# A change to a kernel

A Trainium2 kernel in raw Bass. Each change is traced through the code before it is run; then its result is given, and at the end why.

## The inputs

The reference program's inputs, by name, type and shape:

~~~text
x: float32 [2, 256, 128]
ctx_1024: float32 [2, 512, 128]
mask_BxSxS2_bk1: bool [2, 256, 512]
L0_attn_ln1_g: float32 [128]
L0_attn_ln1_b: float32 [128]
L0_attn_ln_g: float32 [128]
L0_attn_ln_b: float32 [128]
L0_attn_w1_w: float32 [128, 128]
L0_attn_w1_b: float32 [128]
L0_attn_v1_w: float32 [128, 128]
L0_attn_v1_b: float32 [128]
L0_attn_w2_w: float32 [128, 128]
L0_attn_w2_b: float32 [128]
L0_attn_conv_w: float32 [128, 1, 3]
L0_attn_dt_w: float32 [128, 128]
L0_attn_dt_b: float32 [128]
L0_attn_Bp_w: float32 [128, 16]
L0_attn_Bp_b: float32 [16]
L0_attn_Cp_w: float32 [128, 16]
L0_attn_Cp_b: float32 [16]
L0_attn_A_log: float32 [128, 16]
L0_attn_D_p: float32 [128]
L0_attn_ln2_g: float32 [128]
L0_attn_ln2_b: float32 [128]
L0_attn_ff1_w: float32 [128, 384]
L0_attn_ff1_b: float32 [384]
L0_attn_ff2_w: float32 [384, 128]
L0_attn_ff2_b: float32 [128]
L0_xattn_cos: float32 [512, 32]
L0_xattn_sin: float32 [512, 32]
L0_xattn_ln_lat_g: float32 [128]
L0_xattn_ln_lat_b: float32 [128]
L0_xattn_ln_ctx_g: float32 [128]
L0_xattn_ln_ctx_b: float32 [128]
L0_xattn_Wq: float32 [128, 1024]
L0_xattn_Wkv: float32 [128, 2048]
L0_xattn_Wo: float32 [1024, 128]
L0_xattn_bo: float32 [128]
L0_ffn_router_w: float32 [8, 128]
L0_ffn_expert_w1: float32 [8, 512, 128]
L0_ffn_expert_w2: float32 [8, 128, 512]
L1_attn_Wd_q_w: float32 [128, 64]
L1_attn_Wd_q_b: float32 [64]
L1_attn_Wu_q_w: float32 [64, 128]
L1_attn_Wu_q_b: float32 [128]
L1_attn_Wq_r_w: float32 [64, 128]
L1_attn_Wq_r_b: float32 [128]
L1_attn_Wk_r_w: float32 [128, 128]
L1_attn_Wk_r_b: float32 [128]
L1_attn_Wd_kv_w: float32 [128, 64]
L1_attn_Wd_kv_b: float32 [64]
L1_attn_Wu_k_w: float32 [64, 128]
L1_attn_Wu_k_b: float32 [128]
L1_attn_Wu_v_w: float32 [64, 128]
L1_attn_Wu_v_b: float32 [128]
L1_attn_Wo_w: float32 [128, 128]
L1_attn_Wo_b: float32 [128]
L1_xattn_Wq: float32 [128, 16, 8]
L1_xattn_bq: float32 [16, 8]
L1_xattn_Wk: float32 [128, 16, 8]
L1_xattn_bk: float32 [16, 8]
L1_xattn_Wv: float32 [128, 16, 8]
L1_xattn_bv: float32 [16, 8]
L1_xattn_Wo: float32 [16, 8, 128]
L1_xattn_bo: float32 [128]
L1_ffn_gate_w: float32 [32, 128]
L1_ffn_e_bias: float32 [32]
L1_ffn_up_w: float32 [32, 64, 128]
L1_ffn_down_w: float32 [32, 128, 64]
L1_ffn_shared_up_w: float32 [256, 128]
L1_ffn_shared_down_w: float32 [128, 256]
~~~

## The kernel

This version passes the check below. Parts that the changes do not touch are left out, as marked.

~~~python
from contextlib import ExitStack
import numpy as np
from concourse import mybir
P = 128
D = 128
B, T = 2, 256
N = B * T
NJ = N // P
CS = 512
NC_TILES = B * CS // P
STATE = 16
GD = P // STATE
NG = D // GD
H = 16
DH0 = 64
DH = 8
NPAIR = H // 2
HB = H // 2
NB = 2 * B
FF = 3
E0, F0 = 8, 512 // P
E1, I1 = 32, 64
C1 = E1 * I1 // P
SH = 256 // P
PARTS = 3
STACK = PARTS * PARTS * DH
EPS = 1e-5
CLIP = 11.0
BIG = 2.0 ** 100
FAR = 3.0e38
VEC = {}
# ... lines 32 to 38 left out
NVEC = sum(w for _, w in VEC.values())
ROWV = ("ln1_g", "ln1_b", "w2_b", "ff2_b", "bo0", "Wu_v_b", "Wo_b", "bv", "bo1")
NORMS = ("ln1", "ln", "ctx", "ln2", "post0", "lat", "post1", "post2", "post3", "post4", "post5")
def program(nc, a, out):
    f32, bf16, u8 = mybir.dt.float32, mybir.dt.bfloat16, mybir.dt.uint8
    ALU, ACT, AX = mybir.AluOpType, mybir.ActivationFunctionType, mybir.AxisListType
    ctx = ExitStack()
    with ctx:
        def sb(name, shape, dt=f32):
            return ctx.enter_context(nc.sbuf_tensor(name, shape, dt))
        def sem(name):
            return ctx.enter_context(nc.semaphore(name))
        def region(name, words):
            t = sb(name, [P, words])
            def take(at, shape, dt=f32):
                n = int(np.prod(shape[1:])) // {f32: 1, bf16: 2, u8: 4}[dt]
                piece = t[0:shape[0], at:at + n]
                names = "abcde"[:len(shape) - 1]
                piece = piece if dt == f32 else piece.bitcast(dt)
                if len(shape) == 2:
                    return piece
                return piece.rearrange(f"p ({' '.join(names)}) -> p {' '.join(names)}",
                                       **dict(zip(names[1:], shape[2:])))
            return take
# ... lines 63 to 69 left out
        w_a1 = sb("w_a1", [P, 2 * 64 + 3 * P])
        w_u1 = sb("w_u1", [P, 3, P])
        rope1 = sb("rope1", [P, 2, T])
        w_x1 = sb("w_x1", [P, 4, D])
# ... lines 74 to 77 left out
        sel = region("sel", 1024)
        sel_g = sel(0, [P, NG, P], bf16)
        sel_e = sel(0, [PARTS * E1, C1, P], bf16)
        attn_w = region("attn_w", 5 * 8 * P)
# ... lines 82 to 87 left out
        qs = late(0, [STACK + PARTS, H, N], bf16)
# ... lines 89 to 94 left out
        cmf = late(4096, [E1, 2, N])
        def v(name, i=0, rows=P):
            at = VEC[name][0] + i
            return vec[0:rows, at:at + 1]
        def rv4(name):
            return rowv[:, ROWV.index(name):ROWV.index(name) + 1, :].broadcast_to([P, NJ, D])
# ... lines 101 to 128 left out
        ctx_r = region("ctx_r", 3 * 1024)
        rope0 = ctx_r(0, [P, 2, CS])
        cxnT = ctx_r(1024, [P, B * CS])
        cx = ctx_r(2048, [P, NC_TILES, D])
        parts1 = {"qa": ctx_r(0, [P, PARTS, N], bf16), "ka": ctx_r(768, [P, PARTS, N], bf16),
                  "qx": ctx_r(0, [P, PARTS, N], bf16), "kx": ctx_r(1536, [P, PARTS, B * CS], bf16)}
        cxT = ctx_r(2048, [P, B * CS])
        kT0 = big1(0, [P, 2, B * CS])
        kt1 = big1(2048, [P, 2, CS])
        kt2 = big1(3072, [P, 2, CS])
        qT0 = big1(4096, [P, 2, N])
        ex = big1(5120, [P, 3, 1024])
# ... lines 141 to 153 left out
        ks = {"a": big2(0, [P, H, N], bf16), "x": big1(0, [P, H, B * CS], bf16)}
# ... lines 155 to 175 left out
        cmb = sb("cmb", [P, NJ, E1])
        hh = big2(0, [P, C1, N])
        hsh = big1(0, [P, SH, N])
        ps = ctx.enter_context(nc.psum_tensor("ps", [P, 8, 512], f32))
        LAST = {"a": "k", "x": "q"}
        scr = {k: nc.dram_tensor(f"parts_{k}", [PARTS, 1 if k[0] == LAST[k[1]] else PARTS, P, w],
                                 bf16, kind="Internal").ap()
               for k, w in (("qa", N), ("ka", N), ("qx", N), ("kx", B * CS))}
        ld = {k: sem(f"loaded_{k}") for k in (
            "x", "vec", "rowv", "ident", "mix", "sel", "cx", "cxT", "ff", "rope0", "x0", "e0", "a1",
            "x1", "mask", "e1", "ones_a", "ones_x")}
        norm_var = sem("norm_var")
        norm_rstd = sem("norm_rstd")
        norm_out = sem("norm_out")
        consts = sem("consts")
        dve_own, act_own, pool_own = sem("dve_own"), sem("act_own"), sem("pool_own")
        S = {k: sem(k) for k in (
# ... lines 193 to 203 left out
            "g1_ps", "g1_exp", "cmb_done", "cmbT_ps", "cms_done", "up1_ps", "relu_done", "cb_ps",
            "h1_done", "sq_even", "sq_odd", "y1_ps", "rope_signed", "ones")}
        for L in "ax":
            for k in ("q_parts", "k_parts", "q_scr", "k_scr", "stack0", "stack1", "smax_ps",
                      "redmax", "mT_ps", "nm_done", "nm_stack0", "nm_stack1", "s_ps", "e_exp", "e_used", "o_sb",
                      "oT_ps", "o_norm", "aT_ps", "aT_done", "y_ps"):
                S[f"{L}_{k}"] = sem(f"{L}_{k}")
        def normed_tiles(name, j=None):
            tiles = [NC_TILES if n == "ctx" else NJ for n in NORMS[:NORMS.index(name) + 1]]
            return sum(tiles) if j is None else sum(tiles[:-1]) + j + 1
        def own(eng, chain):
            count = [0]
            def link(ins):
                count[0] += 1
                ins.then_inc(chain, 1)
                eng.wait_ge(chain, count[0])
            return link
        ORDER = [4 * (s % 4) + s // 4 for s in range(NG)]
        KEYS = {"a": T, "x": CS}
        MT_BANK = (4, 7, 7, 7)
        AHEAD = {"a": 12, "x": 16}
        def row_steps(L):
            return 2 * HB * KEYS[L] // 512
        def row_bank(L, m):
            return 6 + m % 2 if m >= row_steps(L) + AHEAD[L] else m % 4
        def rows_beside(L, n):
            m = row_steps(L) + AHEAD[L] + 2 * n
            return [(i,) + divmod(i, row_steps(L)) for i in (m, m + 1) if i < NB * row_steps(L)]
        def last_rows(L, n):
            for _, k, i in rows_beside(L, n):
                if i == row_steps(L) - 1:
                    return [k]
            return []
        UP1 = (2, 3, 0, 1)
        def hidden(m):
            return hsh[:, m, :] if m < SH else hh[:, m - SH, :]
        block = ctx.enter_context(nc.Block())
        def stack(eng, L, which, b):
            dst, w = (qs, T) if which == "q" else (ks[L], KEYS[L])
            rows = scr[which + L].rearrange("x y (d h) t -> (x y d) h t", h=H)
            last = which == LAST[L]
            eng.wait_ge(S[f"{L}_{which}_scr"], 16 if last else 16 * PARTS)
            copies = PARTS if last else 1
            for i in range(copies):
                n = STACK // copies
                eng.dma_start(dst[i * n:(i + 1) * n, :, b * w:(b + 1) * w],
                              rows[:, :, b * w:(b + 1) * w]).then_inc(S[f"{L}_stack{b}"], 16)
        @block.sync
        def _(sp):
            sp.dma_start(x[:], a["x"]).then_inc(ld["x"], 16)
# ... lines 254 to 256 left out
            sp.dma_start(w_mix[:], a["w_mix"]).then_inc(ld["mix"], 16)
            sp.dma_start(sel_g[:], a["sel_g"]).then_inc(ld["sel"], 16)
            sp.dma_start(sel_y[:], a["sel_y"]).then_inc(ld["sel"], 16)
            sp.dma_start(cx[:], a["cx"]).then_inc(ld["cx"], 16)
            sp.dma_start(w_ff[:], a["w_ff"]).then_inc(ld["ff"], 16)
            sp.dma_start(w_x1[:], a["w_x1"]).then_inc(ld["x1"], 16)
            sp.dma_start(rope0[:], a["rope0"]).then_inc(ld["rope0"], 16)
            sp.dma_start(w_x0[:], a["w_x0"]).then_inc(ld["x0"], 16)
            sp.dma_start(neg_i[:], a["neg_i"]).then_inc(ld["mask"], 16)
            sp.dma_start(w_r0[:], a["w_r0"]).then_inc(ld["e0"], 16)
            sp.dma_start(w_up0[:], a["w_up0"]).then_inc(ld["e0"], 16)
            sp.dma_start(w_dn0[:], a["w_dn0"]).then_inc(ld["e0"], 16)
            sp.dma_start(w_a1[:], a["w_a1"]).then_inc(ld["a1"], 16)
            sp.dma_start(w_u1[:], a["w_u1"]).then_inc(ld["a1"], 16)
            sp.dma_start(rope1[:], a["rope1"]).then_inc(ld["a1"], 16)
            sp.dma_start(w_g1[:], a["w_g1"]).then_inc(ld["e1"], 16)
            sp.dma_start(w_sh[:], a["w_sh"]).then_inc(ld["e1"], 16)
            sp.dma_start(eb[:], a["eb"].partition_broadcast(P)).then_inc(ld["e1"], 16)
            def park(L, which):
                s = f"{L}_{which}"
                sp.wait_ge(S[f"{s}_parts"], 1)
                for i in range(1 if which == LAST[L] else PARTS):
                    sp.dma_start(scr[which + L][:, i].rearrange("p r t -> r p t"),
                                 parts1[which + L]).then_inc(S[f"{s}_scr"], 16)
            def spread_max(L):
                for k in range(NB):
                    b, h0 = k // 2, HB * (k % 2)
                    sp.wait_ge(S[f"{L}_nm_done"], k + 1)
                    for i in range(PARTS):
                        sp.dma_start(qs[STACK + i:STACK + i + 1, h0:h0 + HB, b * T:(b + 1) * T],
                                     nmp[:, k % 2, i, :]).then_inc(S[f"{L}_nm_stack{k % 2}"], 16)
            sp.wait_ge(S["cxnT_ps"], 2)
            sp.dma_start(cxT, a["cxT"]).then_inc(ld["cxT"], 16)
            sp.wait_ge(S["y0_ps"], 1)
            sp.dma_start(mq8, a["mq8"]).then_inc(ld["mask"], 16)
            sp.dma_start(mk8, a["mk8"]).then_inc(ld["mask"], 16)
            sp.dma_start(ks["a"][STACK:STACK + PARTS, :, :], a["ones"][:, :, 0:N]
                         ).then_inc(ld["ones_a"], 16)
            sp.dma_start(w_up1, a["w_up1"]).then_inc(ld["e1"], 16)
            sp.dma_start(w_dn1, a["w_dn1"]).then_inc(ld["e1"], 16)
            park("x", "k")
            sp.wait_ge(S["dn0_ps"], E0)
            sp.dma_start(ks["x"][STACK:STACK + PARTS, :, :], a["ones"]).then_inc(ld["ones_x"], 16)
            for b in range(B):
                stack(sp, "x", "k", b)
            park("a", "q")
            stack(sp, "a", "q", 0)
            park("a", "k")
            stack(sp, "a", "k", 0)
            spread_max("a")
            sp.wait_ge(S["a_s_ps"], B * (H // 4) * (T // P))
            park("x", "q")
            stack(sp, "x", "q", 0)
            spread_max("x")
            sp.wait_ge(S["x_s_ps"], B * (H // 4) * (CS // P))
            sp.dma_start(sel_e, a["sel_e"]).then_inc(ld["e1"], 16)
            sp.wait_ge(norm_out, normed_tiles(NORMS[-1]))
            sp.dma_start(out, normed[:]).then_inc(S["stored"], 16)
# ... lines 315 to 326 left out
            def root(name):
                k = NORMS.index(name)
                nt = NC_TILES if name == "ctx" else NJ
                pool.wait_ge(norm_var, k + 1)
                link(nc.gpsimd.tensor_scalar(vareps[:, 0:nt], meanvar[:, k, 0:nt, 1], EPS, None,
                                             ALU.add))
                nc.gpsimd.tensor_tensor(rstd[:, k, 0:nt], vareps[:, 0:nt], neghalf[:, 0:nt],
                                        ALU.pow).then_inc(norm_rstd, 1)
                pool.wait_ge(norm_rstd, k + 1)
# ... lines 336 to 353 left out
            def rotated0(c, b):
                n = B * c + b
                pool.wait_ge(S["k0_mul"], 2 * n + 2)
                if c >= 2:
                    pool.wait_ge(S["s0_ps"], 4 * (c - 1))
                nc.gpsimd.tensor_tensor(kT0[:, c % 2, b * CS:(b + 1) * CS], kt1[:, n % 2, :],
                                        kt2[:, n % 2, :], ALU.add).then_inc(S["k0_done"], 1)
# ... lines 361 to 402 left out
        def _(act):
            link = own(act, act_own)
            def to_cols(dst, bank, ready, done, scale=None, bias=None, n=1):
                act.wait_ge(S[ready], n)
                if scale is None:
                    nc.scalar.activation(dst, ps[:, bank, :], ACT.Copy).then_inc(S[done], 1)
                else:
                    nc.scalar.activation(dst, ps[:, bank, :], ACT.Identity, scale=scale,
                                         bias=bias).then_inc(S[done], 1)
# ... lines 412 to 442 left out
            for i in range(2):
                to_cols(cxnT[:, i * 512:(i + 1) * 512], 6 + i, "cxnT_ps", "cxnT_done",
                        v("ctx_g"), v("ctx_b"), i + 1)
            def evac0(c, kind):
                if kind == "q":
                    act.wait_ge(S["q0_ps"], c + 1)
# ... lines 449 to 488 left out
            for i in range(2):
                act.wait_ge(S["kx_ps"], i + 1)
                nc.scalar.activation(kxf[:, i * 512:(i + 1) * 512], ps[:, 4 + i, :], ACT.Identity,
                                     bias=v("bk")).then_inc(S["kx_done"], 1)
            to_cols(xT[:], 0, "xT_ps", "xT_done", n=4)
            act.wait_ge(S["r0_max"], 1)
# ... lines 495 to 505 left out
            nc.scalar.activation(latent, ps[:, 1, :], ACT.Identity, bias=v("Wd_b")
                                 ).then_inc(S["cdown_done"], 1)
            def attend(L):
                nk = KEYS[L] // P
                scale = 1.0 / float(np.sqrt(np.float32(H + 64 + 64))) if L == "a" else 1.0
                for n in range(B * (H // 4) * nk):
                    act.wait_ge(S[f"{L}_s_ps"], n + 1)
                    if n >= 3:
                        act.wait_ge(S[f"{L}_e_used"], n - 2)
                    nc.scalar.activation(ex1[:, n % 3, :].rearrange("p (r n) -> p r n", r=2),
                                         ps[:, 2 * (n % 2):2 * (n % 2) + 2, :], ACT.Exp, scale=scale
                                         ).then_inc(S[f"{L}_e_exp"], 1)
                act.wait_ge(S[f"{L}_aT_ps"], 1)
                nc.scalar.activation(aoT1[:], ps[:, 6, :], ACT.Copy).then_inc(S[f"{L}_aT_done"], 1)
            stack(act, "a", "q", 1)
            stack(act, "a", "k", 1)
            attend("a")
            to_cols(xT[:], 0, "xT_ps", "xT_done", n=6)
            stack(act, "x", "q", 1)
            attend("x")
            to_cols(xT[:], 0, "xT_ps", "xT_done", n=7)
            act.wait_ge(S["g1_ps"], 1)
            nc.scalar.activation(lg1[:, 0], ps[:, 1, 0:NJ * E1].rearrange("p (j e) -> p j e", j=NJ),
                                 ACT.Exp, scale=-1.0).then_inc(S["g1_exp"], 1)
            for m in range(SH + C1):
                act.wait_ge(S["up1_ps"], m + 1)
                if m >= 4 and m % 2:
# ... lines 533 to 540 left out
        def _(dve):
            link = own(dve, dve_own)
            def layernorm(name, src, dst, meanwhile=None):
                k = NORMS.index(name)
                nt = src.shape[1]
# ... lines 546 to 560 left out
            def split(src, parts, rest, done):
                link(nc.vector.tensor_copy(parts[0], src))
                link(nc.vector.tensor_tensor(rest, src, parts[0], ALU.subtract))
                link(nc.vector.tensor_copy(parts[1], rest))
                nc.vector.tensor_tensor(parts[2], rest, parts[1], ALU.subtract).then_inc(done, 1)
# ... lines 566 to 626 left out
            def rotary(c, b):
                n = B * c + b
                for i, dst in enumerate((kt1, kt2)):
                    dve.wait_ge(S["k0_ps"], 2 * n + i + 1)
                    if n >= 2:
                        dve.wait_ge(S["k0_done"], n - 1)
                    nc.vector.tensor_tensor(dst[:, n % 2, :], ps[:, 6 + i, :], rope0[:, i, :],
                                            ALU.mult).then_inc(S["k0_mul"], 1)
            for b in range(B):
                rotary(0, b)
            def add_and_norm(bank, ready, n, res, name, meanwhile=None):
                dve.wait_ge(S[ready], n)
                dve.wait_ge(S["res_ready"], res)
                link(nc.vector.tensor_tensor(flat(summed), ps[:, bank, :], flat(resid), ALU.add))
                layernorm(name, summed[:], x, meanwhile)
            add_and_norm(4, "ff2_ps", 1, 2, "post0", lambda: rotary(1, 0))
            def normed0(c, b):
                dve.wait_ge(S["o0_ps"], 2 * c + b + 1)
                dst = aoT[:, c, b * T:(b + 1) * T]
                link(nc.vector.reciprocal(dst, ps[:, 4 + b, T:2 * T]))
                nc.vector.tensor_tensor(dst, ps[:, 4 + b, 0:T], dst, ALU.mult
                                        ).then_inc(S["o0_norm"], 1)
# ... lines 649 to 687 left out
            for e in range(E0):
# ... lines 689 to 696 left out
                if e == 0:
                    dve.wait_ge(ld["mask"], 48)
                    nc.vector.tensor_scalar(mq[:], mq8[:], -BIG, None, ALU.mult
                                            ).then_inc(S["mask_done"], 1)
# ... lines 701 to 707 left out
            def values_of(L):
                return v1[L][:, :, 0:H * 2 * DH].rearrange("p j (h w) -> p j h w", h=H)[:, :, :, 0:DH]
            def rotated(i, banks, biases, dst, done):
                dve.wait_ge(S["qa_ps"], i + 1)
                cos = rope1[:, 0:1, :].broadcast_to([P, B, T])
# ... lines 713 to 718 left out
                link(nc.vector.scalar_tensor_tensor(dtmp[:, 2, :], ps[:, banks[0], :], v(biases[0]),
                                                    dtmp[:, 0, :], ALU.add, ALU.add))
                nc.vector.tensor_tensor(dst, dtmp[:, 2, :], dtmp[:, 1, :], ALU.add).then_inc(done, 1)
                dve.wait_ge(done, i + 1)
            dve.wait_ge(S["ones"], 1)
# ... lines 724 to 740 left out
            def row_max(L, m, k, i):
# ... lines 742 to 747 left out
                if L == "x":
                    nc.vector.tensor_tensor_reduce(ps[:, bank, :], ps[:, bank, :],
                                                   mq[:, 2 * b + q, :], 1.0, -FAR, ALU.add, ALU.max,
                                                   dst).then_inc(S[f"{L}_redmax"], 1)
                else:
                    nc.vector.tensor_reduce(
                        dst, ps[:, bank, :].rearrange("p (h k) -> p h k", h=heads), AX.X, ALU.max
                    ).then_inc(S[f"{L}_redmax"], 1)
            def minus_max(L, k):
                m = k % 2
                dve.wait_ge(S[f"{L}_mT_ps"], k + 1)
                if k >= 2:
                    dve.wait_ge(S[f"{L}_nm_stack{m}"], 16 * PARTS * (k // 2))
                link(nc.vector.tensor_scalar(nm[:, m, 0, :], ps[0:HB, MT_BANK[k], 0:T], -1.0, None,
                                             ALU.mult))
                split(nm[:, m, 0, :], [nmp[:, m, i, :] for i in range(3)],
                      nm[:, m, 1, :], S[f"{L}_nm_done"])
            def attend(L, factor):
                nk = KEYS[L] // P
                for m in range(row_steps(L) + AHEAD[L]):
                    k, i = divmod(m, row_steps(L))
                    row_max(L, m, k, i)
                    if i == row_steps(L) - 1:
                        minus_max(L, k)
                for n in range(B * 4 * nk):
                    for m, k, i in rows_beside(L, n):
                        row_max(L, m, k, i)
                    if n % nk == nk - 1:
                        i = n // nk
                        b, g = divmod(i, H // 4)
                        dve.wait_ge(S[f"{L}_e_used"], n + 1)
                        nc.vector.tensor_copy(og[:, g, b * T:(b + 1) * T], ps[:, 4 + i % 2, 0:T]
                                              ).then_inc(S[f"{L}_o_sb"], 1)
                    for k in last_rows(L, n):
                        minus_max(L, k)
                for g in range(H // 4):
                    dve.wait_ge(S[f"{L}_oT_ps"], g + 1)
                    t = ps[:, 6 + g % 2, :].rearrange("p (j h r) -> p j h r", j=NJ, h=4)
                    rd = rden[:, :, 4 * g:4 * g + 4]
                    link(nc.vector.reciprocal(rd, t[:, :, :, DH]))
                    if factor != 1.0:
                        link(nc.vector.tensor_scalar(rd, rd, factor, None, ALU.mult))
                    for j in range(NJ):
                        ins = nc.vector.tensor_tensor(
                            ao1[:, j, 4 * g:4 * g + 4, :], t[:, j, :, 0:DH],
                            rden[:, j, 4 * g:4 * g + 4].rearrange("p (h o) -> p h o", o=1)
                            .broadcast_to([P, 4, DH]), ALU.mult)
                    ins.then_inc(S[f"{L}_o_norm"], 1)
            attend("a", 1.0)
            add_and_norm(7, "a_y_ps", 1, 4, "post3")
            dve.wait_ge(S["qx_ps"], 1)
            nc.vector.tensor_scalar(qf[:, 0, :], ps[:, 4, :], v("bq"), None, ALU.add
                                    ).then_inc(S["qx_done"], 1)
            dve.wait_ge(S["qx_done"], 1)
            dve.wait_ge(S["a_q_scr"], 16 * PARTS)
            split(qf[:, 0, :], [parts1["qx"][:, i, :] for i in range(3)], cv[:, 0, :], S["x_q_parts"])
            attend("x", 1.0 / float(np.sqrt(np.float32(DH))))
            add_and_norm(7, "x_y_ps", 1, 5, "post4")
            dve.wait_ge(S["g1_exp"], 1)
            link(nc.vector.tensor_scalar(lg1[:, 1], lg1[:, 0], 1.0, None, ALU.add))
            link(nc.vector.reciprocal(lg1[:, 2], lg1[:, 1]))
            dve.wait_ge(ld["e1"], 16 * 6)
            link(nc.vector.tensor_tensor(lg1[:, 3], lg1[:, 2],
                                         eb[:, :].rearrange("p (o e) -> p o e", o=1)
# ... lines 812 to 872 left out
        def _(pe):
            def mm(o, lhsT, rhs, start=True, stop=True, shared=False):
                return nc.tensor.matmul(o, lhsT, rhs, start=start, stop=stop, skip_group_check=shared)
            def to_cols(bank, src, done, norm=None):
                for j in range(NJ):
                    if norm:
                        pe.wait_ge(norm_out, normed_tiles(norm, j))
                    ins = nc.tensor.transpose(ps[:, bank, j * P:(j + 1) * P], src[:, j, :], ident[:])
                ins.then_inc(S[done], 1)
            def to_rows(bank, cols, w, done):
                for j in range(NJ):
                    for c, (lhs, rhs) in enumerate(zip(cols, w)):
                        ins = mm(ps[:, bank, j * D:(j + 1) * D], lhs[:, j * P:(j + 1) * P], rhs,
                                 c == 0, c == len(w) - 1)
                ins.then_inc(S[done], 1)
# ... lines 888 to 899 left out
            mm(ps[:, 5, :], w_mix[:, 4, :], xc[:]).then_inc(S["BC_ps"], 1)
            pe.wait_ge(ld["sel"], 32)
            pe.wait_ge(S["delta_parts"], 1)
            pe.wait_ge(S["gate_done"], 1)
            def y_of(s0):
                pe.wait_ge(S["hC_done"], s0 + 4)
                if s0 == 0:
                    pe.wait_ge(S["BC_done"], 2)
                for q in range(4):
                    ins = mm(ps[32 * q:32 * q + 32, 4, :], sel_y[:, s0 // 4, :],
                             hC[:, (s0 + q) % 8, :], s0 == 0, s0 == NG - 4)
                ins.then_inc(S["y_ps"], 1)
# ... lines 912 to 928 left out
            def project0(c, step):
                if step < 2:
                    n = B * c + step
                    for i in range(2):
                        if n:
                            pe.wait_ge(S["k0_mul"], 2 * (n - 1) + i + 1)
                        if step == 0:
                            pe.wait_ge(S["v0_done"], 2 * (c if c >= 2 else c + 1))
                            if c >= 2:
                                pe.wait_ge(S["q0_done"], c)
# ... lines 939 to 947 left out
            def values0(c, i):
                for k in range(4):
                    t = 4 * i + k
                    ins = mm(ps[:, 7 - i, k * P:(k + 1) * P], cxnT[:, t * P:(t + 1) * P],
                             w_x0[:, c, 2, :])
                ins.then_inc(S["v0_ps"], 1)
# ... lines 954 to 970 left out
            def logits0(n):
                c, u = divmod(n, 4)
                b, s = divmod(u, 2)
                if n >= 2:
                    pe.wait_ge(S["e0_exp"], n - 1)
                for r in range(2):
                    for k in range(2):
                        at = b * CS + (2 * s + k) * P
                        ins = mm(ps[:, 2 * (n % 2) + r, k * T:(k + 1) * T],
                                 kT0[64 * r:64 * r + 64, c % 2, at:at + P],
                                 qT0[64 * r:64 * r + 64, c % 2, b * T:(b + 1) * T])
                ins.then_inc(S["s0_ps"], 1)
            def mix0(n):
                c, u = divmod(n, 4)
                b, s = divmod(u, 2)
                pe.wait_ge(S["e0_clip"], n + 1)
                if s == 0 and c:
                    pe.wait_ge(S["o0_norm"], 2 * (c - 1) + b + 1)
                for k in range(2):
                    for r in range(2):
                        e = ex[:, n % 3, r * 512 + k * T:r * 512 + (k + 1) * T]
                        ins = mm(ps[64 * r:64 * r + 64, 4 + b, 0:T],
                                 v0[:, c % 2, 4 * b + 2 * s + k, r, :], e, s == k == 0, False, True)
                ins.then_inc(S["e0_used"], 1)
            def output0(c):
                pe.wait_ge(S["o0_norm"], 2 * (c + 1))
                if c == 0:
                    pe.wait_ge(S["v0_done"], 2 * NPAIR)
                for j in range(NJ):
                    ins = mm(ps[:, 6, j * D:(j + 1) * D], aoT[:, c, j * P:(j + 1) * P],
                             w_x0[:, c, 4, :], c == j == 0, c == NPAIR - 1 and j == NJ - 1, True)
                return ins
            def denominators0(c, b):
                pe.wait_ge(S["e0_tot"], 2 * c + b + 1)
                for r in range(2):
                    ins = mm(ps[64 * r:64 * r + 64, 4 + b, T:2 * T], ones0,
                             etot[:, b, r * T:(r + 1) * T], False, True, True)
                ins.then_inc(S["o0_ps"], 1)
# ... lines 1009 to 1041 left out
            output0(NPAIR - 1).then_inc(S["y0_ps"], 1)
            pe.wait_ge(ld["x1"], 16)
            pe.wait_ge(ld["cxT"], 16)
            for i in range(2):
# ... lines 1046 to 1060 left out
            def up0(e):
                for c in range(F0):
                    n = F0 * e + c
                    if n >= 3:
                        pe.wait_ge(S["up0_act"], n - 2)
                    mm(ps[:, n % 3, :], w_up0[:, e, c * P:(c + 1) * P], xT[:]
                       ).then_inc(S["up0_ps"], 1)
# ... lines 1068 to 1078 left out
            pe.wait_ge(S["xT_done"], 5)
            mm(ps[:, 1, :], w_a1[:, 0:128], xT[:]).then_inc(S["cdown_ps"], 1)
            pe.wait_ge(S["vx_done"], 2)
            for i in range(2):
# ... lines 1083 to 1091 left out
            ins.then_inc(S["va_ps"], 1)
            def attend(L):
                heads, nk = 512 // KEYS[L], KEYS[L] // P
                pe.wait_ge(S[f"{L}_stack0"], 16 * (1 + PARTS))
                pe.wait_ge(ld[f"ones_{L}"], 16)
                def rows(m, k, i):
                    b = k // 2
                    q, h0 = divmod(i * heads, HB)
                    h0 += HB * (k % 2)
                    j = 2 * b + q
                    bank = row_bank(L, m)
                    if m >= 4:
                        pe.wait_ge(S[f"{L}_redmax"], m - (1 if bank >= 6 else 3))
                    if bank == 7:
                        pe.wait_ge(S[f"{L}_nm_done"], k)
                    if k == NB // 2 and i == 0:
                        pe.wait_ge(S[f"{L}_stack1"], 16 * (1 + PARTS))
                    for h in range(heads):
                        ins = mm(ps[:, bank, h * KEYS[L]:(h + 1) * KEYS[L]],
                                 qs[0:STACK, h0 + h, j * P:(j + 1) * P],
                                 ks[L][0:STACK, h0 + h, b * KEYS[L]:(b + 1) * KEYS[L]])
                    ins.then_inc(S[f"{L}_smax_ps"], 1)
                def max_cols(k):
                    b, h0 = k // 2, HB * (k % 2)
                    pe.wait_ge(S[f"{L}_redmax"], (k + 1) * row_steps(L))
                    for q in range(2):
                        ins = nc.tensor.transpose(ps[0:HB, MT_BANK[k], q * P:(q + 1) * P],
                                                  mx[L][:, 2 * b + q, h0:h0 + HB], ident[:])
                    ins.then_inc(S[f"{L}_mT_ps"], 1)
                def logits(n):
                    b, g, k = n // (4 * nk), n // nk % 4, n % nk
                    if n >= 2:
                        pe.wait_ge(S[f"{L}_e_exp"], n - 1)
                    if g % 2 == 0 and k == 0:
                        pe.wait_ge(S[f"{L}_nm_stack{g // 2}"], 16 * PARTS * (b + 1))
                    rows = STACK + PARTS
                    for r in range(2):
                        bank = 2 * (n % 2) + r
                        for i in range(2):
                            h = 4 * g + 2 * r + i
                            ins = mm(ps[:, bank, i * T:(i + 1) * T],
                                     ks[L][0:rows, h, b * KEYS[L] + k * P:b * KEYS[L] + (k + 1) * P],
                                     qs[0:rows, h, b * T:(b + 1) * T], L == "a" or i == 0, L == "a", L == "x")
                        if L == "x":
                            for i in range(2):
                                ins = mm(ps[:, bank, i * T:(i + 1) * T], neg_i[:], mk[:, b, k, :],
                                         False, i == 1, True)
                    ins.then_inc(S[f"{L}_s_ps"], 1)
                def values(n):
# ... lines 1141 to 1147 left out
                    for r in range(4):
                        ins = mm(ps[32 * r:32 * r + 32, 4 + i % 2, 0:T],
                                 v1[L][:, b * nk + k, 2 * DH * (4 * g + r):2 * DH * (4 * g + r) + 32],
                             ex1[:, n % 3, r * T:(r + 1) * T],
                                 k == 0, k == nk - 1)
                    ins.then_inc(S[f"{L}_e_used"], 1)
                total = B * 4 * nk
                for m in range(row_steps(L) + AHEAD[L]):
                    k, i = divmod(m, row_steps(L))
                    rows(m, k, i)
                    if i == row_steps(L) - 1:
                        max_cols(k)
                pe.wait_ge(S[f"{L}_redmax"], row_steps(L) + AHEAD[L])
                logits(0)
                for n in range(total):
                    if n + 1 < total:
                        logits(n + 1)
                    for m, k, i in rows_beside(L, n):
                        rows(m, k, i)
                    values(n)
                    for k in last_rows(L, n):
                        max_cols(k)
                pe.wait_ge(S[f"{L}_nm_done"], NB)
                for g in range(4):
                    pe.wait_ge(S[f"{L}_o_sb"], 4 + g + 1)
# ... lines 1173 to 1189 left out
            pe.wait_ge(S["xT_done"], 6)
            mm(ps[:, 4, :], w_x1[:, 0, :], xT[:]).then_inc(S["qx_ps"], 1)
            pe.wait_ge(S["mask_done"], 2)
            pe.wait_ge(S["vx_done"], 2)
            attend("x")
            to_cols(0, x, "xT_ps", "post4")
            pe.wait_ge(ld["e1"], 96)
            pe.wait_ge(S["xT_done"], 7)
            for j in range(NJ):
                ins = mm(ps[:, 1, j * E1:(j + 1) * E1], xT[:, j * P:(j + 1) * P], w_g1[:])
            ins.then_inc(S["g1_ps"], 1)
            def up1(m):
                if m == 3:
                    pe.wait_ge(S["g1_exp"], 1)
                if m >= 4:
                    pe.wait_ge(S["relu_done"], m - 3)
                w = w_sh[:, m, :] if m < SH else w_up1[:, m - SH, :]
                mm(ps[:, UP1[m % 4], :], w, xT[:]).then_inc(S["up1_ps"], 1)
            def down1(m):
                w = w_sh[:, SH + m, :] if m < SH else w_dn1[:, m - SH, :]
                for j in range(NJ):
                    ins = mm(ps[:, 7, j * D:(j + 1) * D], hidden(m)[:, j * P:(j + 1) * P], w,
                             m == j == 0, m == SH + C1 - 1 and j == NJ - 1, True)
                return ins
            EARLY = 12
# ... lines 1215 to 1233 left out
                    pe.wait_ge(S["h1_done"], c)
                    ins = down1(SH + c - 1)
            ins.then_inc(S["y1_ps"], 1)
_BY_D = np.arange(P).reshape(H, DH).T.reshape(-1)
def _constants():
    bf16 = mybir.dt.np(mybir.dt.bfloat16)
    p = np.arange(P)
    c = {"ident": np.eye(P, dtype=np.float32), "neg_i": (-BIG * np.eye(P)).astype(bf16)}
    sel = np.zeros((P, NG, P))
    for g in range(NG):
        sel[g * GD + p // STATE, g, p] = 1
    c["sel_g"] = sel.astype(bf16)
    sel = np.zeros((P, NG // 4, 32), np.float32)
    for i in range(NG // 4):
        sel[p, i, GD * i + p // STATE] = 1
    c["sel_y"] = sel
    sel = np.zeros((PARTS, E1, C1, P))
    for i in range(C1):
        sel[:, 2 * i + p // I1, i, p] = 1
    c["sel_e"] = sel.reshape(PARTS * E1, C1, P).astype(bf16)
    c["ones"] = np.ones((PARTS, H, B * CS), bf16)
    ids = np.arange(D // 2, dtype=np.float32)
    theta = np.float32(10000.0) ** (np.float32(-2.0) * ids) / np.float32(D // 2)
    r = np.arange(T, dtype=np.float32)[None, :] * theta[:, None].astype(np.float32)
    cos, sin = np.repeat(np.cos(r), 2, 0), np.repeat(np.sin(r), 2, 0)
    sign = np.where(p % 2 == 0, -1.0, 1.0)[:, None]
    c["rope1"] = np.stack([cos, sin * sign], 1).astype(np.float32)[_BY_D]
    c["rope_sign"] = np.where(p % DH0 < DH0 // 2, -1.0, 1.0).astype(np.float32)[:, None]
    return c
def _layout(i):
    c = _constants()
    i = {k: np.asarray(x) for k, x in i.items()}
    L0, X0, F, L1, X1, F1 = (lambda k, q=q: i[q + k] for q in (
        "L0_attn_", "L0_xattn_", "L0_ffn_", "L1_attn_", "L1_xattn_", "L1_ffn_"))
    col = lambda x: x.reshape(-1, 1)
    by_d = lambda x: x[_BY_D].reshape(-1, 1)
    half = np.arange(P) ^ (DH0 // 2)
    pair = np.arange(P) ^ 1
    a_log = L0("A_log")
    cols = {
        "w1_b": col(L0("w1_b")), "v1_b": col(L0("v1_b")), "ln_g": col(L0("ln_g")),
        "ln_b": col(L0("ln_b")), "conv": L0("conv_w")[:, 0, :], "dt_b": col(L0("dt_b")),
        "Bp_b": col(np.tile(L0("Bp_b"), GD)), "Cp_b": col(np.tile(L0("Cp_b"), GD)),
        "A_log": a_log.reshape(NG, P).T, "D_p": col(L0("D_p")),
        "ln2_g": col(L0("ln2_g")), "ln2_b": col(L0("ln2_b")), "ff1_b": L0("ff1_b").reshape(FF, P).T,
        "lat_g": col(X0("ln_lat_g")), "lat_b": col(X0("ln_lat_b")), "ctx_g": col(X0("ln_ctx_g")),
        "ctx_b": col(X0("ln_ctx_b")), "rope_sign": c.pop("rope_sign"),
        "Wd_b": col(np.concatenate([L1("Wd_q_b"), L1("Wd_kv_b")])),
        "Wu_q_b": by_d(L1("Wu_q_b")), "Wq_r_b": by_d(L1("Wq_r_b")),
        "Wq_s_b": by_d(L1("Wq_r_b")[pair]), "Wu_k_b": by_d(L1("Wu_k_b")),
        "Wk_r_b": by_d(L1("Wk_r_b")), "Wk_s_b": by_d(L1("Wk_r_b")[pair]),
        "bq": by_d(X1("bq").reshape(-1)), "bk": by_d(X1("bk").reshape(-1)),
    }
    chunks = lambda w: w.reshape(-1, P, w.shape[-1]).transpose(1, 0, 2)
    a = dict(c)
    a["vec"] = np.concatenate([cols[k] for k in VEC], 1)
    a["rowv"] = np.stack([L0("ln1_g"), L0("ln1_b"), L0("w2_b"), L0("ff2_b"), X0("bo"), L1("Wu_v_b"),
                          L1("Wo_b"), X1("bv").reshape(D), X1("bo")])
    a["x"] = i["x"].reshape(NJ, P, D).transpose(1, 0, 2)
    a["cx"] = i["ctx_1024"].reshape(NC_TILES, P, D).transpose(1, 0, 2)
    a["cxT"] = i["ctx_1024"].reshape(B * CS, D).T
    a["w_mix"] = np.stack([L0("w1_w"), L0("v1_w"), L0("dt_w"), np.tile(L0("Bp_w"), (1, GD)),
                           np.tile(L0("Cp_w"), (1, GD)), L0("w2_w")], 1)
    a["w_ff"] = np.concatenate([L0("ff1_w").reshape(D, FF, P), chunks(L0("ff2_w"))], 1)
    a["rope0"] = np.stack([np.tile(X0("cos").T, (4, 1)), np.tile(X0("sin").T, (4, 1))], 1)
    wk, wv = X0("Wkv")[:, :1024].reshape(D, NPAIR, P), X0("Wkv")[:, 1024:].reshape(D, NPAIR, P)
    a["w_x0"] = np.stack([wk, wk[:, :, half], wv, X0("Wq").reshape(D, NPAIR, P), chunks(X0("Wo"))], 2)
    a["w_r0"] = F("router_w").T
    a["w_up0"] = F("expert_w1").transpose(2, 0, 1)
    a["w_dn0"] = F("expert_w2").reshape(E0, D, F0, P).transpose(3, 0, 2, 1)
    a["w_a1"] = np.concatenate([L1("Wd_q_w"), L1("Wd_kv_w"), L1("Wk_r_w")[:, _BY_D],
                                L1("Wk_r_w")[:, pair][:, _BY_D],
                                L1("Wo_w")], 1)
    a["w_u1"] = np.concatenate([
        np.stack([L1("Wu_q_w")[:, _BY_D], L1("Wq_r_w")[:, _BY_D], L1("Wq_r_w")[:, pair][:, _BY_D]], 1),
        np.stack([L1("Wu_k_w")[:, _BY_D], L1("Wu_v_w"), np.zeros_like(L1("Wu_v_w"))], 1)])
    a["w_x1"] = np.stack([X1("Wq").reshape(D, D)[:, _BY_D], X1("Wk").reshape(D, D)[:, _BY_D], X1("Wv").reshape(D, D),
                          X1("Wo").reshape(D, D)], 1)
    mask = i["mask_BxSxS2_bk1"]
    a["mq8"] = mask.reshape(NJ, P, CS).transpose(1, 0, 2)
    a["mk8"] = mask.reshape(B, T, CS // P, P).transpose(3, 0, 2, 1)
    a["w_g1"] = F1("gate_w").T
    a["eb"] = F1("e_bias")
    a["w_up1"] = F1("up_w").reshape(C1, P, D).transpose(2, 0, 1)
    a["w_dn1"] = F1("down_w").transpose(0, 2, 1).reshape(C1, P, D).transpose(1, 0, 2)
    a["w_sh"] = np.concatenate([F1("shared_up_w").reshape(SH, P, D).transpose(2, 0, 1),
                                chunks(F1("shared_down_w").T)], 1)
    return {k: np.ascontiguousarray(x) for k, x in a.items()}
def kernel(**inputs):
    import concourse.bacc as bacc
    from concourse.bass_utils import run_bass_kernel_spmd
    nc = bacc.Bacc("TRN2", target_bir_lowering=False, num_devices=1)
    arrays = _layout(inputs)
    aps = {k: nc.dram_tensor(f"in_{k}", x.shape, mybir.dt.from_np(x.dtype), kind="ExternalInput").ap()
           for k, x in arrays.items()}
    out = nc.dram_tensor("out", (P, NJ, D), mybir.dt.float32, kind="ExternalOutput").ap()
    program(nc, aps, out)
    r = run_bass_kernel_spmd(nc, [{f"in_{k}": x for k, x in arrays.items()}], core_ids=[0])
    return r.results[0]["out"].transpose(1, 0, 2).reshape(B, T, D)
~~~

## The check

Each version is built for the chip and then run in the instruction-level simulator with its race detector on. The run must end, and the outputs must be finite and agree with the reference within bounds. A version can fail by a data race, a semaphore race, a deadlock, NaN or inf, wrong values, a read of memory that it has not written, or a refusal by the build. The simulator fills memory that was never written with NaN and refuses most reads of bytes that still belong to an earlier tile.

## Change 1, to the kernel above

~~~diff
--- before.py
+++ after.py
@@ -132,6 +132,7 @@
         cx = ctx_r(2048, [P, NC_TILES, D])
         parts1 = {"qa": ctx_r(0, [P, PARTS, N], bf16), "ka": ctx_r(768, [P, PARTS, N], bf16),
                   "qx": ctx_r(0, [P, PARTS, N], bf16), "kx": ctx_r(1536, [P, PARTS, B * CS], bf16)}
+        sel_s = attn_w(2 * C1 * P, [P, 4, PARTS, STACK], bf16)
         cxT = ctx_r(2048, [P, B * CS])
         kT0 = big1(0, [P, 2, B * CS])
         kt1 = big1(2048, [P, 2, CS])
@@ -178,12 +179,12 @@
         hsh = big1(0, [P, SH, N])
         ps = ctx.enter_context(nc.psum_tensor("ps", [P, 8, 512], f32))
         LAST = {"a": "k", "x": "q"}
-        scr = {k: nc.dram_tensor(f"parts_{k}", [PARTS, 1 if k[0] == LAST[k[1]] else PARTS, P, w],
-                                 bf16, kind="Internal").ap()
-               for k, w in (("qa", N), ("ka", N), ("qx", N), ("kx", B * CS))}
+        SPREADS = B * H // 2
+        scr = {k: nc.dram_tensor(f"parts_{k}", [P, PARTS, w], bf16, kind="Internal").ap()
+               for k, w in (("qa", N), ("kx", B * CS))}
         ld = {k: sem(f"loaded_{k}") for k in (
             "x", "vec", "rowv", "ident", "mix", "sel", "cx", "cxT", "ff", "rope0", "x0", "e0", "a1",
-            "x1", "mask", "e1", "ones_a", "ones_x")}
+            "x1", "mask", "e1", "ones_a", "ones_x", "sel_s")}
         norm_var = sem("norm_var")
         norm_rstd = sem("norm_rstd")
         norm_out = sem("norm_out")
@@ -204,7 +205,7 @@
             "g1_ps", "g1_exp", "cmb_done", "cmbT_ps", "cms_done", "up1_ps", "relu_done", "cb_ps",
             "h1_done", "sq_even", "sq_odd", "y1_ps", "rope_signed", "ones")}
         for L in "ax":
-            for k in ("q_parts", "k_parts", "q_scr", "k_scr", "stack0", "stack1", "smax_ps",
+            for k in ("q_parts", "k_parts", "scr", "stack", "spread_ps", "spread", "smax_ps",
                       "redmax", "mT_ps", "nm_done", "nm_stack0", "nm_stack1", "s_ps", "e_exp", "e_used", "o_sb",
                       "oT_ps", "o_norm", "aT_ps", "aT_done", "y_ps"):
                 S[f"{L}_{k}"] = sem(f"{L}_{k}")
@@ -238,16 +239,13 @@
         def hidden(m):
             return hsh[:, m, :] if m < SH else hh[:, m - SH, :]
         block = ctx.enter_context(nc.Block())
-        def stack(eng, L, which, b):
-            dst, w = (qs, T) if which == "q" else (ks[L], KEYS[L])
-            rows = scr[which + L].rearrange("x y (d h) t -> (x y d) h t", h=H)
-            last = which == LAST[L]
-            eng.wait_ge(S[f"{L}_{which}_scr"], 16 if last else 16 * PARTS)
-            copies = PARTS if last else 1
-            for i in range(copies):
-                n = STACK // copies
-                eng.dma_start(dst[i * n:(i + 1) * n, :, b * w:(b + 1) * w],
-                              rows[:, :, b * w:(b + 1) * w]).then_inc(S[f"{L}_stack{b}"], 16)
+        def stack(eng, L, pieces):
+            eng.wait_ge(S[f"{L}_scr"], 16)
+            key, dst = ("qa", qs) if L == "a" else ("kx", ks["x"])
+            for c in pieces:
+                eng.dma_start(dst[DH * c:DH * c + DH, :, :],
+                              scr[key][:, c // PARTS, :].rearrange("(h d) t -> d h t", d=DH)
+                              ).then_inc(S[f"{L}_stack"], 16)
         @block.sync
         def _(sp):
             sp.dma_start(x[:], a["x"]).then_inc(ld["x"], 16)
@@ -273,11 +271,8 @@
             sp.dma_start(w_sh[:], a["w_sh"]).then_inc(ld["e1"], 16)
             sp.dma_start(eb[:], a["eb"].partition_broadcast(P)).then_inc(ld["e1"], 16)
             def park(L, which):
-                s = f"{L}_{which}"
-                sp.wait_ge(S[f"{s}_parts"], 1)
-                for i in range(1 if which == LAST[L] else PARTS):
-                    sp.dma_start(scr[which + L][:, i].rearrange("p r t -> r p t"),
-                                 parts1[which + L]).then_inc(S[f"{s}_scr"], 16)
+                sp.wait_ge(S[f"{L}_{which}_parts"], 1)
+                sp.dma_start(scr[which + L], parts1[which + L]).then_inc(S[f"{L}_scr"], 16)
             def spread_max(L):
                 for k in range(NB):
                     b, h0 = k // 2, HB * (k % 2)
@@ -292,21 +287,16 @@
             sp.dma_start(mk8, a["mk8"]).then_inc(ld["mask"], 16)
             sp.dma_start(ks["a"][STACK:STACK + PARTS, :, :], a["ones"][:, :, 0:N]
                          ).then_inc(ld["ones_a"], 16)
+            sp.dma_start(sel_s, a["sel_s"]).then_inc(ld["sel_s"], 16)
             sp.dma_start(w_up1, a["w_up1"]).then_inc(ld["e1"], 16)
             sp.dma_start(w_dn1, a["w_dn1"]).then_inc(ld["e1"], 16)
             park("x", "k")
             sp.wait_ge(S["dn0_ps"], E0)
             sp.dma_start(ks["x"][STACK:STACK + PARTS, :, :], a["ones"]).then_inc(ld["ones_x"], 16)
-            for b in range(B):
-                stack(sp, "x", "k", b)
+            stack(sp, "x", range(0, 9))
             park("a", "q")
-            stack(sp, "a", "q", 0)
-            park("a", "k")
-            stack(sp, "a", "k", 0)
+            stack(sp, "a", range(0, 5))
             spread_max("a")
-            sp.wait_ge(S["a_s_ps"], B * (H // 4) * (T // P))
-            park("x", "q")
-            stack(sp, "x", "q", 0)
             spread_max("x")
             sp.wait_ge(S["x_s_ps"], B * (H // 4) * (CS // P))
             sp.dma_start(sel_e, a["sel_e"]).then_inc(ld["e1"], 16)
@@ -506,6 +496,14 @@
             nc.scalar.activation(latent, ps[:, 1, :], ACT.Identity, bias=v("Wd_b")
                                  ).then_inc(S["cdown_done"], 1)
             def attend(L):
+                dst = ks["a"] if L == "a" else qs
+                for n in range(SPREADS):
+                    b, h = divmod(2 * n, H)
+                    act.wait_ge(S[f"{L}_spread_ps"], n + 1)
+                    nc.scalar.activation(
+                        dst[0:STACK, h:h + 2, b * T:(b + 1) * T],
+                        ps[0:STACK, 5 + n % 2, :].rearrange("p (h t) -> p h t", h=2), ACT.Copy
+                    ).then_inc(S[f"{L}_spread"], 1)
                 nk = KEYS[L] // P
                 scale = 1.0 / float(np.sqrt(np.float32(H + 64 + 64))) if L == "a" else 1.0
                 for n in range(B * (H // 4) * nk):
@@ -517,11 +515,9 @@
                                          ).then_inc(S[f"{L}_e_exp"], 1)
                 act.wait_ge(S[f"{L}_aT_ps"], 1)
                 nc.scalar.activation(aoT1[:], ps[:, 6, :], ACT.Copy).then_inc(S[f"{L}_aT_done"], 1)
-            stack(act, "a", "q", 1)
-            stack(act, "a", "k", 1)
+            stack(act, "a", range(5, 9))
             attend("a")
             to_cols(xT[:], 0, "xT_ps", "xT_done", n=6)
-            stack(act, "x", "q", 1)
             attend("x")
             to_cols(xT[:], 0, "xT_ps", "xT_done", n=7)
             act.wait_ge(S["g1_ps"], 1)
@@ -799,7 +795,7 @@
             nc.vector.tensor_scalar(qf[:, 0, :], ps[:, 4, :], v("bq"), None, ALU.add
                                     ).then_inc(S["qx_done"], 1)
             dve.wait_ge(S["qx_done"], 1)
-            dve.wait_ge(S["a_q_scr"], 16 * PARTS)
+            dve.wait_ge(S["a_scr"], 16)
             split(qf[:, 0, :], [parts1["qx"][:, i, :] for i in range(3)], cv[:, 0, :], S["x_q_parts"])
             attend("x", 1.0 / float(np.sqrt(np.float32(DH))))
             add_and_norm(7, "x_y_ps", 1, 5, "post4")
@@ -1092,8 +1088,21 @@
             ins.then_inc(S["va_ps"], 1)
             def attend(L):
                 heads, nk = 512 // KEYS[L], KEYS[L] // P
-                pe.wait_ge(S[f"{L}_stack0"], 16 * (1 + PARTS))
-                pe.wait_ge(ld[f"ones_{L}"], 16)
+                heads_per_spread = 2 // heads
+                pe.wait_ge(ld["sel_s"], 16)
+                pe.wait_ge(S[f"{L}_{LAST[L]}_parts"], 1)
+                def spread(n):
+                    b, h = divmod(2 * n, H)
+                    at = 32 * (h // 4)
+                    if n >= 2:
+                        pe.wait_ge(S[f"{L}_spread"], n - 1)
+                    for r in range(2):
+                        for i in range(PARTS):
+                            ins = mm(ps[0:STACK, 5 + n % 2, r * T:(r + 1) * T],
+                                     sel_s[at:at + 32, h % 4 + r, i, :],
+                                     parts1[LAST[L] + L][at:at + 32, i, b * T:(b + 1) * T],
+                                     i == 0, i == PARTS - 1)
+                    ins.then_inc(S[f"{L}_spread_ps"], 1)
                 def rows(m, k, i):
                     b = k // 2
                     q, h0 = divmod(i * heads, HB)
@@ -1104,8 +1113,8 @@
                         pe.wait_ge(S[f"{L}_redmax"], m - (1 if bank >= 6 else 3))
                     if bank == 7:
                         pe.wait_ge(S[f"{L}_nm_done"], k)
-                    if k == NB // 2 and i == 0:
-                        pe.wait_ge(S[f"{L}_stack1"], 16 * (1 + PARTS))
+                    if i < HB // heads:
+                        pe.wait_ge(S[f"{L}_spread"], HB // 2 * k + h0 % HB // 2 + 1)
                     for h in range(heads):
                         ins = mm(ps[:, bank, h * KEYS[L]:(h + 1) * KEYS[L]],
                                  qs[0:STACK, h0 + h, j * P:(j + 1) * P],
@@ -1152,9 +1161,16 @@
                                  k == 0, k == nk - 1)
                     ins.then_inc(S[f"{L}_e_used"], 1)
                 total = B * 4 * nk
+                for n in range(2):
+                    spread(n)
+                pe.wait_ge(S[f"{L}_stack"], 16 * PARTS * PARTS)
+                pe.wait_ge(ld[f"ones_{L}"], 16)
                 for m in range(row_steps(L) + AHEAD[L]):
                     k, i = divmod(m, row_steps(L))
                     rows(m, k, i)
+                    n, more = divmod(m + 1, heads_per_spread)
+                    if not more and n + 1 < SPREADS:
+                        spread(n + 1)
                     if i == row_steps(L) - 1:
                         max_cols(k)
                 pe.wait_ge(S[f"{L}_redmax"], row_steps(L) + AHEAD[L])
@@ -1234,7 +1250,6 @@
                     pe.wait_ge(S["h1_done"], c)
                     ins = down1(SH + c - 1)
             ins.then_inc(S["y1_ps"], 1)
-_BY_D = np.arange(P).reshape(H, DH).T.reshape(-1)
 def _constants():
     bf16 = mybir.dt.np(mybir.dt.bfloat16)
     p = np.arange(P)
@@ -1251,13 +1266,19 @@
     for i in range(C1):
         sel[:, 2 * i + p // I1, i, p] = 1
     c["sel_e"] = sel.reshape(PARTS * E1, C1, P).astype(bf16)
+    sel = np.zeros((P // DH, DH, 4, PARTS, PARTS, PARTS, DH))
+    for h in range(H):
+        for d in range(DH):
+            for i in range(PARTS):
+                sel[h, d, h % 4, i, :, i, d] = 1
+    c["sel_s"] = sel.reshape(P, 4, PARTS, STACK).astype(bf16)
     c["ones"] = np.ones((PARTS, H, B * CS), bf16)
     ids = np.arange(D // 2, dtype=np.float32)
     theta = np.float32(10000.0) ** (np.float32(-2.0) * ids) / np.float32(D // 2)
     r = np.arange(T, dtype=np.float32)[None, :] * theta[:, None].astype(np.float32)
     cos, sin = np.repeat(np.cos(r), 2, 0), np.repeat(np.sin(r), 2, 0)
     sign = np.where(p % 2 == 0, -1.0, 1.0)[:, None]
-    c["rope1"] = np.stack([cos, sin * sign], 1).astype(np.float32)[_BY_D]
+    c["rope1"] = np.stack([cos, sin * sign], 1).astype(np.float32)
     c["rope_sign"] = np.where(p % DH0 < DH0 // 2, -1.0, 1.0).astype(np.float32)[:, None]
     return c
 def _layout(i):
@@ -1266,7 +1287,6 @@
     L0, X0, F, L1, X1, F1 = (lambda k, q=q: i[q + k] for q in (
         "L0_attn_", "L0_xattn_", "L0_ffn_", "L1_attn_", "L1_xattn_", "L1_ffn_"))
     col = lambda x: x.reshape(-1, 1)
-    by_d = lambda x: x[_BY_D].reshape(-1, 1)
     half = np.arange(P) ^ (DH0 // 2)
     pair = np.arange(P) ^ 1
     a_log = L0("A_log")
@@ -1279,10 +1299,9 @@
         "lat_g": col(X0("ln_lat_g")), "lat_b": col(X0("ln_lat_b")), "ctx_g": col(X0("ln_ctx_g")),
         "ctx_b": col(X0("ln_ctx_b")), "rope_sign": c.pop("rope_sign"),
         "Wd_b": col(np.concatenate([L1("Wd_q_b"), L1("Wd_kv_b")])),
-        "Wu_q_b": by_d(L1("Wu_q_b")), "Wq_r_b": by_d(L1("Wq_r_b")),
-        "Wq_s_b": by_d(L1("Wq_r_b")[pair]), "Wu_k_b": by_d(L1("Wu_k_b")),
-        "Wk_r_b": by_d(L1("Wk_r_b")), "Wk_s_b": by_d(L1("Wk_r_b")[pair]),
-        "bq": by_d(X1("bq").reshape(-1)), "bk": by_d(X1("bk").reshape(-1)),
+        "Wu_q_b": col(L1("Wu_q_b")), "Wq_r_b": col(L1("Wq_r_b")),
+        "Wq_s_b": col(L1("Wq_r_b")[pair]), "Wu_k_b": col(L1("Wu_k_b")), "Wk_r_b": col(L1("Wk_r_b")),
+        "Wk_s_b": col(L1("Wk_r_b")[pair]), "bq": col(X1("bq")), "bk": col(X1("bk")),
     }
     chunks = lambda w: w.reshape(-1, P, w.shape[-1]).transpose(1, 0, 2)
     a = dict(c)
@@ -1301,13 +1320,12 @@
     a["w_r0"] = F("router_w").T
     a["w_up0"] = F("expert_w1").transpose(2, 0, 1)
     a["w_dn0"] = F("expert_w2").reshape(E0, D, F0, P).transpose(3, 0, 2, 1)
-    a["w_a1"] = np.concatenate([L1("Wd_q_w"), L1("Wd_kv_w"), L1("Wk_r_w")[:, _BY_D],
-                                L1("Wk_r_w")[:, pair][:, _BY_D],
+    a["w_a1"] = np.concatenate([L1("Wd_q_w"), L1("Wd_kv_w"), L1("Wk_r_w"), L1("Wk_r_w")[:, pair],
                                 L1("Wo_w")], 1)
     a["w_u1"] = np.concatenate([
-        np.stack([L1("Wu_q_w")[:, _BY_D], L1("Wq_r_w")[:, _BY_D], L1("Wq_r_w")[:, pair][:, _BY_D]], 1),
-        np.stack([L1("Wu_k_w")[:, _BY_D], L1("Wu_v_w"), np.zeros_like(L1("Wu_v_w"))], 1)])
-    a["w_x1"] = np.stack([X1("Wq").reshape(D, D)[:, _BY_D], X1("Wk").reshape(D, D)[:, _BY_D], X1("Wv").reshape(D, D),
+        np.stack([L1("Wu_q_w"), L1("Wq_r_w"), L1("Wq_r_w")[:, pair]], 1),
+        np.stack([L1("Wu_k_w"), L1("Wu_v_w"), np.zeros_like(L1("Wu_v_w"))], 1)])
+    a["w_x1"] = np.stack([X1("Wq").reshape(D, D), X1("Wk").reshape(D, D), X1("Wv").reshape(D, D),
                           X1("Wo").reshape(D, D)], 1)
     mask = i["mask_BxSxS2_bk1"]
     a["mq8"] = mask.reshape(NJ, P, CS).transpose(1, 0, 2)
~~~

### Trace

1. The diff, hunk by hunk.
 - `sel_s`: a new bf16 view in `attn_w` at word `2*C1*P`.
 - `scr`: keeps only `qa` and `kx`, each `[P, PARTS, w]`. `SPREADS` = 16, and `ld["sel_s"]` is new.
 - Semaphores: `q_scr`, `k_scr`, `stack0` and `stack1` give way to `scr`, `stack`, `spread_ps` and `spread`.
 - `stack`: copies 8-row pieces and counts in `{L}_stack`. `park` becomes one DMA.
 - sp: loads `sel_s`, drops the parking of `ka` and `qx`, and drops its wait on `a_s_ps`.
 - ACT `attend`: 16 copies from banks 5 and 6 into `ks["a"]` or `qs`. Its `x` stack goes.
 - DVE: waits `a_scr` 16.
 - PE `attend`: `spread(n)` writes banks 5 and 6, and `rows` waits on `spread` where `i < HB // heads`.
 - Constants: `sel_s` is added and the `_BY_D` permutation is removed.

2. Space and placement of `sel_s`. C1 = 16, so the offset is 4096 words. The tile is 4*3*72 = 864 bf16 = 432 words, ending at 4528 of 5120. `w_up1` and `w_dn1` need 2048 words each. The places of `mq8` and `mk8` are in left-out lines, so whether they share these words cannot be settled here. The old `w_x0` contents were last read before `y0_ps`, which sp waits for before the load.

3. Does the selector build the same stack? `sel[h, d, h % 4, i, :, i, d] = 1` sends part i of (h, d) to rows 24x + 8i + d for every x. The DMA side puts part `c // 3` in rows 8c to 8c+7, which is part x at 24x + 8y. All nine pairs are formed. For h = 6, `at` = 32, covering heads 4 to 7, and slots `h % 4 + r` = 2 and 3 pick heads 6 and 7. Each sum holds one nonzero value, already bf16, so the fp32 PSUM value casts back exactly. Removing `_BY_D` from weights, biases and `rope1` leaves rows in (h, d) order throughout, matching `"(h d) t -> d h t"`. Values agree.

4. Is the matmul legal? K = 32 at start partitions 0, 32, 64 and 96, with output on partitions 0 to 71 of one bank, 256 fp32 columns. Each three-matmul group closes before the next opens, so `first_mm` clearing the bank's bits harms nothing. Different row tiles into one bank at once collide, by the Trainium skill's PSUM page. Spread 0 (row 0, bank 5) and spread 2 (row 32, bank 5) are separated by `spread >= 1`, which needs spread 0 finished and copied. That closes it.

5. DMA counts. `a_stack`: 5 copies on sp plus 4 on ACT give 144. `x_stack`: 9 on sp give 144. PE waits for `16 * PARTS * PARTS` = 144, the full sum, so no partial count can satisfy it. `a_scr` and `x_scr` each get one DMA of 16. The DVE wait on `a_scr` covers the read of `qa` before `qx` overwrites it. `ka` is now read by PE, and `qx` occupies words 0 to 767 while `ka` occupies 768 to 1535: no overlap.

6. The removed `a_s_ps` wait. ACT writes `qs[0:72]` only after `x_spread_ps`, whose matmuls follow all of PE's layer-a work, and matmuls complete in order. `spread_max("x")` waits `x_nm_done`, which descends from an x transpose on PE. Both are behind the last read of the old `qs`.

7. Can it deadlock? Layer a has `heads` = 2 and `heads_per_spread` = 1. Spreads 0 and 1 come first, then spread m+2 after row m, ending with 15 at m = 13. Row 0 needs 1, row 3 needs 4, row 8 needs 5, row 16 needs 9, row 19 needs 12; each is issued earlier. Layer x issues a spread after each odd m, ending at m = 27; row 16 needs 5, row 31 is beyond the guarded i. ACT performs all 16 copies before its first Exp, and PE issues all 16 before `logits(0)`. No cycle.

8. Are bytes read before they are written? In layer a, rows with k=3, i=3 wait for 12 + 3 + 1 = 16. `logits(0)` of layer a reads heads 0 to 3 of batch 0, covered by `spread >= 4`. Repeated heads with q = 1 were awaited in the first half of the same k. The stacked operands are ready.

9. Bank reuse of 5 and 6 after the spreads. Bank 6 is also a row bank: `return 6 + m % 2 if m >= row_steps(L) + AHEAD[L]`. For a, that is m >= 20. Spread 15 uses bank `5 + 15 % 2` = 6, and ACT reads it as its 16th copy. What holds row 20's write until that copy is over?

10. PE's waits from spread 15 on. Spread 15 itself waits for `spread >= 14`. Rows 14 and 15 have i = 6 and 7, no spread wait. Rows 16 to 19 wait for 9, 10, 11, 12, all already met. Then `redmax >= 20`, then `logits(0)`, which waits on `a_nm_stack0` (DVE and DMA work for k=0), then `logits(1)`, which has no `e_exp` wait since n < 2. Then `rows_beside("a", 0)` gives m = 20: (k, i) = (2, 4). Here `i < 4` is false, so only `redmax >= 19` is required. It writes all of bank 6, partitions 0 to 127.

11. Could an indirect chain order it? `redmax` is raised by DVE after `smax_ps` of rows that needed at most `spread >= 12`. The mT and nm chain involves PE, DVE and sp only. ACT's `e_exp` would prove all copies done, but it is first awaited after row 20, in `logits(2)` or within `values(0)`, which is called after `rows`. The left-out start of `row_max` would need a wait on `a_spread` to help; that name is new and no DVE hunk adds it. The order is therefore missing: ACT copies 15 and 16 are both free of any awaited value, and copy 16 shares bank 6 with row 20.

12. Layer x repeats it. Row 32 is (2, 0) in bank 6 and waits `spread >= 9`, while the greatest earlier wait is 14. ACT's copy of spread 15 is again unawaited. Bank 5 is less exposed: `values` reaches it at i = 1, after many exps.

13. Weighing. Numerics, counts, deadlock and DMA reuse close. The gap in steps 10 and 11 is a PE write against an ACT read of bank 6 with no semaphore between, also a possible bank collision. In time the copy likely ends well before row 20, but a detector that follows semaphores should report it in layer a. The unseen place of `mq8` beside `sel_s` would, if shared, give a race too. The forecast is a data race.

Verdict before the run: it fails with a data race (chance of passing: 17 in 100).

### Result

The version failed with a data race.

~~~text
PsumBankConflict: PSUM bank conflict (core 0): PE WRITE(ps) and the earlier Activation READ(ps) both use PSUM bank 6, partitions 0-31, and nothing orders them: the earlier instruction is Activation instruction #148 and engine PE is only synchronized with Activation instructions through #146.
Prior Instruction I-878 : ACT Activation wait:S[a_spread_ps]>=16 out=[dt.bfloat16@big2_set+7424:[[16384, 72], [512, 2], [1, 256]]] in=[dt.float32@ps_set+3072:[[4096, 72], [1, 512]], 0, 1, 0] func=ActivationFunctionType.Copy  update:S[a_spread]++1
Current Instruction I-3658 :  PE Matmult wait:S[a_redmax]>=19 out=[dt.float32@ps_set+3072:[[4096, 128], [1, 256]]] in=[dt.bfloat16@big2_set+256:[[16384, 72], [1, 256]], dt.bfloat16@late_set+384:[[16384, 72], [1, 128]]] start_tensor_calc=True stop_tensor_calc=True tile_size=(128, 128) tile_position=(0, 0) 
~~~

## Trying a fix

Steps 9 to 11 found it. I-878, waiting for `a_spread_ps` 16, is spread 15's copy, ACT #148; I-3658, waiting for `a_redmax` 19, is row 20 writing bank 6. PE's last wait, for `a_spread` 14, fits #146. Step 12's layer x needs the same wait.

~~~diff
--- before.py
+++ after.py
@@ -1175,4 +1175,5 @@
                         max_cols(k)
                 pe.wait_ge(S[f"{L}_redmax"], row_steps(L) + AHEAD[L])
+                pe.wait_ge(S[f"{L}_spread"], SPREADS)
                 logits(0)
                 for n in range(total):
~~~

The wait for all 16 copies stands before `logits(0)`, so it precedes row 20 in layer a, row 32 in layer x and every use of bank 5 by `values`. ACT's copies need only `spread_ps`, which PE has raised 16 times by then, so no cycle forms. The remaining risk is a second fault in layer x, which the stopped run never reached: reuse of `qs`, `qx` or left-out aliases. The printed order there appears closed. Chance of passing: 85 in 100.

The patched version passed the check.

The patched version passed, so both layers run clean with the wait; it was not run on a chip. It cures the fault. The try's "PE's last wait, for `a_spread` 14" is false: 14, in `spread(15)`, is the highest, and rows 16 to 19 later wait for 9 to 12. It gives up the overlap of `logits(0)` and `logits(1)` with copies 15 and 16; a wait in `rows` for `bank >= 6` would keep it.

## Why change 1 failed

The rule comes from the message: two engines that use one PSUM bank and quadrant must be ordered. The Trainium skill's PSUM page says such an overlap raises `PSUM_COLLISION` and can corrupt the read, so a chip would be harmed whenever the two meet. How often they meet was not run. Before the change, bank 6 had no spread user beside these rows, so they needed no wait on ACT's copies.

The trace in hindsight. The forecast was right. Steps 9 to 11 decided it and hold: the shared bank, the highest awaited count and the row that passes the guard without a spread wait.

Step 2 guessed that the old `w_x0` lay in `attn_w`, and left the place of `mq8` and `mk8` open. The patched version keeps that layout, so the check found no race there. Step 11 inferred that the unseen start of `row_max` has no spread wait, and the message confirms that no such order exists.

Step 12's layer x case at row 32 was not reported, since the failing run stopped in layer a. The patched version covers it with the same wait.

To carry over. When a change gives a PSUM bank a new reader on another engine, find the highest count of that reader that the writing engine has awaited, by its own wait or through a chain over another engine, before it next writes the bank, above all where the wait sits under a guard such as `i < HB // heads`.
